# A change to a kernel

A Trainium2 kernel in raw Bass. Each change is traced through the code before it is run; then its result is given, and at the end why.

## The inputs

From the reference program:

~~~python
kernel_name = 'mk_early_fusion_d1_tok_img768_r4_7822e2'
~~~

The reference program's inputs, by name, type and shape:

~~~text
x: float32 [32, 3, 224, 224]
txt: float32 [32, 128, 192]
L0_tok_W_lin: float32 [192, 768]
L0_tok_b_lin: float32 [192]
L0_tok_cls_token: float32 [1, 192]
L0_attn_qkv_w: float32 [3, 192, 192]
L0_attn_c_proj_w: float32 [192, 192]
L0_ffn_shared_gate: float32 [192, 384]
L0_ffn_shared_up: float32 [192, 384]
L0_ffn_shared_down: float32 [384, 192]
L0_ffn_routed_gate: float32 [3, 192, 384]
L0_ffn_routed_up: float32 [3, 192, 384]
L0_ffn_routed_down: float32 [3, 384, 192]
L0_ffn_router_w: float32 [192, 3]
L0_ffn_routing_bias: float32 [3]
~~~

## The kernel

This version passes the check below. Parts that the changes do not touch are left out, as marked.

~~~python
from contextlib import ExitStack
import concourse.bass as bass
from concourse import mybir
F32 = mybir.dt.float32
F32R = mybir.dt.float32r
I32 = mybir.dt.int32
ALU = mybir.AluOpType
ACT = mybir.ActivationFunctionType
AX_X = mybir.AxisListType.X
BATCH, CHANNELS, IMAGE = 32, 3, 224
GRID = 14
PATCH = IMAGE // GRID
PATCH_DIM = CHANNELS * PATCH * PATCH
PATCHES = GRID * GRID
TXT, DIM = 128, 192
HEADS, HEAD_DIM = 12, 16
EXPERTS, INNER = 3, 384
FFNS = EXPERTS + 1
TOKENS = 1 + PATCHES + TXT
LN_EPS, RMS_EPS, ATTN_SCALE = 1e-5, 1.1920928955078125e-07, 0.12
RSQRT_MAGIC = 0x5F3759DF
RSQRT_STEPS = 11
P = 128
H = 64
KT = PATCH_DIM // P
TILES = 3
SEEN = 1 + PATCHES
SEEN1 = SEEN - P
TXT1 = P - SEEN1
REAL2 = TXT - TXT1
COLS2 = REAL2 + 1
COLS = 2 * P + COLS2
COLS1 = COLS - P
TILE_AT = [0, P, 2 * P]
TILE_COLS = [P, P, COLS2]
QK = 2 * DIM
REST = DIM - P
WIDE = DIM + REST
BLOCKS = DIM // H
PAIRS = HEADS // 2
GROUP = 4
GROUPS = HEADS // GROUP
SLOT = 32
HALF_V = DIM // 2
QV = DIM + HALF_V
P_LAST = COLS
P_MID = COLS + COLS2
P_COLS = P_MID + COLS1
W_QKV, W_PROJ = 0, 3 * DIM
W_ROWS = 4 * DIM
R_COLS = EXPERTS + EXPERTS % 2
CHUNKS = INNER // P
UNITS = FFNS * CHUNKS
SUMS = 2 * FFNS
SPLIT_AT = [0, 4, 8, 10, 11, 12]
QKV_BANK = [6, 0, 2]
N2_BANK = [3, 6, 7]
VALUE_BANK = [2, 3, 0]
K_BY_DVE = 3
KEEP_BANK = [6, 7, 0, 1]
XT_BANK, YT_BANK, EMBED_BANK, ROUTER_BANK, ROUTE_BANK, PROJ_BANK = 6, 4, 2, 0, 3, 0
SPLIT_PARTS = len(SPLIT_AT) - 1
class Signal:
    def __init__(self, sem, per_batch):
        self.sem, self.per_batch = sem, per_batch
    def at(self, batch, count):
        return self.per_batch * batch + count
def later(batch):
    return not (isinstance(batch, int) and batch == 0)
def build(nc, xp, txt, w_tok, bias, cls, w_a, w_b, w_ffn, w_route, w_down, b_router, rot_cos, rot_sin,
          mask, identity, out):
    with ExitStack() as ctx:
        def sb(name, shape, dt=F32):
            return ctx.enter_context(nc.sbuf_tensor(name, shape, dt))
        def signal(name, per_batch):
            return Signal(ctx.enter_context(nc.semaphore(name)), per_batch)
        def f32(view):
            return view.bitcast(F32)
        ident = sb("ident", [P, P])
        ident_r = sb("ident_r", [P, P], F32R)
        bias_rows = sb("bias_rows", [P, 2, DIM])
        router_bias = sb("router_bias", [R_COLS, 1])
        cos_t = sb("cos_t", [P, 2 * TILES, HEAD_DIM])
        sin_t = sb("sin_t", [P, 2 * TILES, HEAD_DIM // 2])
# ... lines 85 to 90 left out
        wf = sb("wf", [P, UNITS, BLOCKS, 2, P], F32R)
        wr = sb("wr", [P, BLOCKS, R_COLS], F32R)
        w_down_s = sb("w_down_s", [P, UNITS, DIM])
        x_s = sb("x_s", [P, KT, SEEN])
        h0 = sb("h0", [P, TILES, DIM])
        stats = sb("stats", [P, TILES, 6])
        mean_var = sb("mean_var", [P, TILES, 2])
# ... lines 98 to 122 left out
        ht = sb("ht", [P, UNITS, COLS])
# ... lines 124 to 126 left out
        ps = ctx.enter_context(nc.psum_tensor("ps", [P, 8, 512], F32))
        GATE, UP = (2, 4, 6), (3, 5, 7)
        s_const = ctx.enter_context(nc.semaphore("constants_loaded"))
        s_tok = ctx.enter_context(nc.semaphore("embed_weights_loaded"))
        s_rows = ctx.enter_context(nc.semaphore("raw_rows_loaded"))
        s_ffn = [ctx.enter_context(nc.semaphore(f"raw_ffn_{j}_loaded")) for j in range(SPLIT_PARTS)]
        s_down = ctx.enter_context(nc.semaphore("raw_down_loaded"))
        s_rows_split = ctx.enter_context(nc.semaphore("rows_split"))
        s_ffn_split = ctx.enter_context(nc.semaphore("ffn_split"))
        s_clear = ctx.enter_context(nc.semaphore("buffers_cleared"))
        s_power = ctx.enter_context(nc.semaphore("power_kept"))
        s_halve = ctx.enter_context(nc.semaphore("down_halved"))
        x_loaded = signal("x_loaded", 16)
        txt_loaded = signal("txt_loaded", 32)
        res_copied = signal("res_copied", 16)
        stored = signal("stored", 32)
        embedded = signal("embedded", 1)
        n1_turned = signal("n1_turned", 2)
# ... lines 145 to 156 left out
        n1_applied = signal("n1_applied", 1)
# ... lines 158 to 168 left out
        xt2_hi = signal("xt2_hi", BLOCKS)
        route_exp = signal("route_exp", 1)
        tanh_done = signal("tanh_done", UNITS)
        h0_ready = signal("h0_ready", 2)
        n1_moments = signal("n1_moments", 1)
        n1_root = signal("n1_root", 3)
        n1_ready = signal("n1_ready", 1)
# ... lines 176 to 194 left out
        summed = signal("summed", SUMS)
# ... lines 196 to 199 left out
        pick_chain = signal("pick_chain", 7)
        def shaped(view, dims, offset=0):
            return bass.AP(view.tensor, view.offset + offset, [list(view.ap[0]), *dims])
        def accumulator(e, t):
            return ps[0:TILE_COLS[t], (6 if e == 1 else 4) + t // 2, (t % 2) * DIM:(t % 2 + 1) * DIM]
        def qkv_part(t, at, width):
            return ps[:, QKV_BANK[t]:QKV_BANK[t] + 2, at:at + width]
# ... lines 207 to 210 left out
        raw_f = [in_ht[:, SPLIT_AT[j]:SPLIT_AT[j + 1]] for j in range(3)]
        raw_f += [shaped(spare[:], [[BLOCKS * P, 1], [P, BLOCKS], [1, P]]) for spare in (tanh_g, gated)]
        block = ctx.enter_context(nc.Block())
        def turns(engine, turn, last=BATCH - 2):
            with engine.Fori(2, last) as i:
                turn(i, True, True, True, True)
            for i in range(last, BATCH + 1):
                turn(i, i + 2 < BATCH, i + 1 < BATCH, i < BATCH, True)
        def first_turns(turn):
            turn(-1, True, True, False, False)
            turn(0, True, True, True, False)
            turn(1, True, True, True, True)
        @block.sync
        def _(sp):
            sp.dma_start(w_tok_s[:], w_tok).then_inc(s_tok, 16)
            sp.dma_start(x_s[:], xp[0]).then_inc(x_loaded.sem, 16)
            sp.dma_start(bias_rows[1:P, 0, :], bias.partition_broadcast(P - 1)).then_inc(s_const, 16)
            sp.dma_start(bias_rows[0:SEEN1, 1, :], bias.partition_broadcast(SEEN1)).then_inc(s_const, 16)
            sp.dma_start(bias_rows[0:1, 0, :], cls).then_inc(s_const, 16)
            sp.wait_ge(s_clear, 1)
            sp.dma_start(h0[SEEN1:P, 1, :], txt[0, 0:TXT1, :]).then_inc(txt_loaded.sem, 16)
            sp.dma_start(h0[0:REAL2, 2, :], txt[0, TXT1:TXT, :]).then_inc(txt_loaded.sem, 16)
            sp.dma_start(ident[:], identity).then_inc(s_const, 16)
            sp.dma_start(cos_t[:], rot_cos).then_inc(s_const, 16)
            sp.dma_start(sin_t[:], rot_sin).then_inc(s_const, 16)
            sp.dma_start(causal[:], mask).then_inc(s_const, 16)
            sp.dma_start(router_bias[:], b_router).then_inc(s_const, 16)
            sp.dma_start(raw_a, w_a).then_inc(s_rows, 16)
            sp.dma_start(raw_b, w_b).then_inc(s_rows, 16)
            sp.dma_start(raw_r, w_route).then_inc(s_rows, 16)
            for j in range(SPLIT_PARTS):
                sp.dma_start(raw_f[j], w_ffn[:, SPLIT_AT[j]:SPLIT_AT[j + 1]]).then_inc(s_ffn[j], 16)
            sp.dma_start(w_down_s[:], w_down).then_inc(s_down, 16)
            def turn(i, E, L, A, F):
                b0, b1, b2, b3 = i + 2, i + 1, i, i - 1
                if L:
                    if A:
                        sp.wait_ge(h1_ready.sem, h1_ready.at(b2, 1))
                    sp.wait_ge(h0_ready.sem, h0_ready.at(b1, 2))
                    sp.wait_ge(txt_loaded.sem, txt_loaded.at(b1, 32))
                    sp.dma_start(residual[:], h0[:]).then_inc(res_copied.sem, 16)
                if E:
                    sp.wait_ge(n1_applied.sem, n1_applied.at(b1, 1))
                    sp.wait_ge(res_copied.sem, res_copied.at(b1, 16))
                    sp.dma_start(h0[SEEN1:P, 1, :], txt[b0, 0:TXT1, :]).then_inc(txt_loaded.sem, 16)
                    sp.dma_start(h0[0:REAL2, 2, :], txt[b0, TXT1:TXT, :]).then_inc(txt_loaded.sem, 16)
                if E and not (isinstance(i, int) and b0 + 1 >= BATCH):
                    sp.wait_ge(embedded.sem, embedded.at(b0, 1))
                    sp.dma_start(x_s[:], xp[b0 + 1]).then_inc(x_loaded.sem, 16)
                if F:
                    sp.wait_ge(summed.sem, summed.at(b3, SUMS))
                    sp.dma_start(out[b3, 0:2 * P, :].rearrange("(t p) d -> p t d", p=P), o[:, 0:2, :]).then_inc(stored.sem, 16)
                    sp.dma_start(out[b3, 2 * P:TOKENS, :], o[0:REAL2, 2, :]).then_inc(stored.sem, 16)
            sp.wait_ge(embedded.sem, embedded.at(0, 1))
            sp.dma_start(x_s[:], xp[1]).then_inc(x_loaded.sem, 16)
            first_turns(turn)
            turns(sp, turn, BATCH - 3)
            sp.wait_ge(stored.sem, stored.at(BATCH - 1, 32))
        @block.tensor
        def _(pe):
            def mm(dst, lhs, rhs, first, last):
                return nc.tensor.matmul(dst, lhs, rhs, start=first, stop=last)
            def turned(dst, src, n):
                return nc.tensor.transpose(dst, src, ident[0:n, 0:n])
            def tile_cols(t):
                return slice(TILE_AT[t], TILE_AT[t] + TILE_COLS[t])
# ... lines 277 to 284 left out
            def turn_wide(half, wide, bank, done):
                for t in range(TILES):
                    n = TILE_COLS[t]
                    last = turned(ps[:, bank + half, tile_cols(t)], wide[0:n, t, half * P:half * P + P], n)
                last.then_inc(done.sem, 1)
            def embed(b):
                pe.wait_ge(x_loaded.sem, x_loaded.at(b, 16))
                for t, n in enumerate((P, SEEN1)):
                    for j in range(KT):
                        last = mm(ps[0:n, EMBED_BANK, t * DIM:(t + 1) * DIM], x_s[:, j, t * P:t * P + n],
                                  w_tok_s[:, j, :], j == 0, j == KT - 1)
                last.then_inc(embedded.sem, 1)
            def unit(k, b, L, A):
                if k == 0:
                    pe.wait_ge(xt2_hi.sem, xt2_hi.at(b, BLOCKS))
                    pe.wait_ge(xt2_lo.sem, xt2_lo.at(b, BLOCKS))
                    pe.wait_ge(route_seen.sem, route_seen.at(b, 1))
                    if L:
                        pe.wait_ge(h0_ready.sem, h0_ready.at(b + 2, 2))
                elif k == 1:
                    if later(b):
                        pe.wait_ge(summed.sem, summed.at(b - 1, SUMS))
                elif k == 2:
                    if A:
                        pe.wait_ge(qt_kept.sem, qt_kept.at(b + 1, PAIRS - 1))
                        pe.wait_ge(kt_kept2.sem, kt_kept2.at(b + 1, PAIRS - 1 - K_BY_DVE))
                else:
                    pe.wait_ge(h_ready.sem, h_ready.at(b, k - 2))
                for j in range(BLOCKS):
                    for w, x in ((0, 0), (0, 1), (1, 0)):
                        first, last = j + w + x == 0, j == BLOCKS - 1 and w == 1
                        mm(ps[:, GATE[k % 3], 0:COLS], wf[0:H, k, j, w, :], xt2[0:H, j, x, :], first, last)
                        done = mm(ps[:, UP[k % 3], 0:COLS], wf[H:P, k, j, w, :], xt2[H:P, j, x, :], first, last)
                done.then_inc(unit_done.sem, 1)
            def score(n, b):
                p = n // 2
                if n:
                    pe.wait_ge(exp_done.sem, exp_done.at(b, n))
                else:
                    pe.wait_ge(qt_kept.sem, qt_kept.at(b, PAIRS))
                    pe.wait_ge(kt_kept.sem, kt_kept.at(b, K_BY_DVE))
                    pe.wait_ge(kt_kept2.sem, kt_kept2.at(b, PAIRS - K_BY_DVE))
                for j in range(2):
                    r = slice(H * j, H * j + H)
                    if n % 2 == 0:
                        mm(ps[:, j, 0:COLS], kt[r, p, 0:P], qt[r, p, :], True, True)
                    else:
                        last = mm(ps[:, j, 0:COLS1], kt[r, p, P:2 * P], qt[r, p, P:COLS], True, True)
                if n % 2 == 0:
                    for j in range(2):
                        r = slice(H * j, H * j + H)
                        last = mm(ps[0:COLS2, j, P_LAST:P_MID], kt[r, p, tile_cols(2)], qt[r, p, tile_cols(2)], True, True)
                last.then_inc(score_done.sem, 1)
# ... lines 338 to 389 left out
            def norm2_turn(b):
                pe.wait_ge(n2_applied.sem, n2_applied.at(b, 1))
                for j in range(BLOCKS):
                    for t in range(TILES):
                        n = TILE_COLS[t]
                        x = rows[0:n, t, j].rearrange("p a d -> p (a d)")
                        last = turned(ps[:, N2_BANK[j], tile_cols(t)], x, n)
                    last.then_inc(n2_turned.sem, 1)
# ... lines 398 to 422 left out
            def route_turn(b):
                pe.wait_ge(route_exp.sem, route_exp.at(b, 1))
                for t in range(TILES):
                    n = TILE_COLS[t]
                    last = turned(ps[0:n, ROUTE_BANK, t * P:(t + 1) * P], route_e[:, tile_cols(t)], P)
                last.then_inc(route_turned.sem, 1)
            def down(e, t, b):
                if t == 0 and e == 0:
                    pe.wait_ge(h_ready.sem, h_ready.at(b, UNITS))
                for c in range(CHUNKS):
                    last = mm(accumulator(e, t), ht[:, CHUNKS * e + c, tile_cols(t)], w_down_s[:, CHUNKS * e + c, :],
                              c == 0, c == CHUNKS - 1)
                if t:
                    last.then_inc(down_done.sem, 1)
            def turn(i, E, L, A, F):
                b0, b1, b2, b3 = i + 2, i + 1, i, i - 1
                for k in range(UNITS):
                    if F:
                        unit(k, b3, L, A)
                    if A:
                        score(k, b2)
                if A:
                    for g in range(GROUPS):
                        value(g, b2, F)
                if F:
                    down(0, 0, b3)
                if A:
                    y_to_rows(b2)
                if L:
                    norm1_turn(b1, F)
                if F:
                    down(0, 1, b3)
                    down(0, 2, b3)
                if L:
                    for t in range(TILES):
                        project_qkv(t, b1, A)
                if A:
                    y_to_cols(b2, F)
                if F and L:
                    pe.wait_ge(squared.sem, squared.at(b1, 1))
                if F:
                    for t in range(TILES):
                        down(1, t, b3)
                if A and L:
                    pe.wait_ge(squared.sem, squared.at(b1, 2))
                if A:
                    project_y(b2)
                if F:
                    pe.wait_ge(summed.sem, summed.at(b3, 2))
                    for t in range(TILES):
                        down(2, t, b3)
                if L:
                    pe.wait_ge(squared.sem, squared.at(b1, 3))
                if E:
                    embed(b0)
                if F:
                    pe.wait_ge(summed.sem, summed.at(b3, 4))
                if A:
                    norm2_turn(b2)
                if F:
                    pe.wait_ge(summed.sem, summed.at(b3, 6))
                    down(3, 0, b3)
                    down(3, 1, b3)
                if A:
                    router(b2)
                if F:
                    down(3, 2, b3)
                if A:
                    route_turn(b2)
                if L:
                    for n in range(2 * PAIRS):
                        qk_turn(n, b1)
            pe.wait_ge(s_clear, 2)
            pe.wait_ge(s_tok, 16)
            embed(0)
            pe.wait_ge(s_const, 16 * 8)
            pe.wait_ge(s_rows_split, 6)
            pe.wait_ge(s_halve, 1)
            turn(-1, True, True, False, False)
            turn(0, True, True, True, False)
            pe.wait_ge(s_ffn_split, 2 * SPLIT_PARTS)
            pe.wait_ge(s_halve, 2)
            turn(1, True, True, True, True)
            turns(pe, turn)
        @block.scalar
        def _(act):
            def copy(dst, src):
                return nc.scalar.activation(dst, src, ACT.Copy)
            def scaled(dst, src, coef, t):
                return nc.scalar.activation(dst, src, ACT.Identity, bias=coef[:, 3, t:t + 1], scale=coef[:, 0, t:t + 1])
# ... lines 513 to 526 left out
            def keep_high(h, dst, bank, turned, b, done):
                act.wait_ge(turned.sem, turned.at(b, h + 1))
                copy(dst, ps[:, bank, 0:COLS]).then_inc(done.sem, 1)
            def turn(i, E, L, A, F):
                b0, b1, b2, b3 = i + 2, i + 1, i, i - 1
                for k in range(UNITS):
                    if F:
# ... lines 534 to 592 left out
                            act.wait_ge(qk_turned.sem, qk_turned.at(b1, 2 * m + 2))
                            copy(kt[:, m, :], ps[:, KEEP_BANK[(2 * m + 1) % 4], 0:COLS]).then_inc(kt_kept2.sem, 1)
            act.wait_ge(s_halve, 1)
            first_turns(turn)
            turns(act, turn)
        @block.gpsimd
        def _(pool):
            def mask_last(p, b):
                pool.wait_ge(exp_done.sem, exp_done.at(b, 2 * p + 1))
                d = probs[0:REAL2, 2 * p:2 * p + 2, P_LAST:P_MID]
                nc.gpsimd.tensor_tensor(d, d, shaped(causal[0:REAL2], [[0, 2], [1, COLS2]]), ALU.mult).then_inc(masked.sem, 1)
            def mask_full(p, b):
                pool.wait_ge(exp_done.sem, exp_done.at(b, 2 * p + 2))
                d = shaped(probs[:], [[P_COLS, 2], [P_MID, 2], [1, P]], 2 * p * P_COLS)
                nc.gpsimd.tensor_tensor(d, d, shaped(causal[:], [[0, 2], [0, 2], [1, P]]), ALU.mult).then_inc(masked.sem, 1)
            def inverse_root(b, moments, mv, coef, root, ready):
                pool.wait_ge(moments.sem, moments.at(b, 1))
                nc.gpsimd.tensor_tensor(coef[:, 1, :], mv[:, :, 1], power[:, 0, :], ALU.add).then_inc(root.sem, 1)
                pool.wait_ge(root.sem, root.at(b, 1))
                nc.gpsimd.tensor_tensor(coef[:, 0, :], coef[:, 1, :], power[:, 1, :], ALU.pow).then_inc(root.sem, 1)
                pool.wait_ge(root.sem, root.at(b, 2))
                nc.gpsimd.tensor_tensor(coef[:, 2, :], mv[:, :, 0], coef[:, 0, :], ALU.mult).then_inc(root.sem, 1)
                pool.wait_ge(root.sem, root.at(b, 3))
                nc.gpsimd.tensor_tensor(coef[:, 3, :], coef[:, 2, :], power[:, 2, :], ALU.mult).then_inc(ready.sem, 1)
            def turn(i, E, L, A, F):
                for p in range(PAIRS):
                    if A:
                        mask_last(p, i)
                        mask_full(p, i)
                    if L and p == 1:
                        inverse_root(i + 1, n1_moments, mean_var, rstd, n1_root, n1_ready)
                if A:
                    inverse_root(i, n2_moments, mean_var2, rstd2, n2_root, n2_ready)
            for n, value in enumerate((LN_EPS, -0.5, -1.0)):
                nc.gpsimd.memset(power[:, n, :], value).then_inc(s_power, 1)
            pool.wait_ge(s_power, 3)
            first_turns(turn)
            turns(pool, turn)
        @block.vector
        def _(dve):
            v = nc.vector
            def gate(k, b):
                dve.wait_ge(tanh_done.sem, tanh_done.at(b, k + 1))
                v.scalar_tensor_tensor(out=gated[:, k % 2, :], in0=tanh_g[:, k % 2, :], scalar=1.0,
                                       in1=ps[:, GATE[k % 3], 0:COLS], op0=ALU.add, op1=ALU.mult).then_inc(gate_used.sem, 1)
            def up(k, b):
                dve.wait_ge(gate_used.sem, gate_used.at(b, k + 1))
                v.tensor_tensor(ht[:, k, :], gated[:, k % 2, :], ps[:, UP[k % 3], 0:COLS], ALU.mult).then_inc(h_ready.sem, 1)
            def sum_up(n, b):
                e = n // 2
                dve.wait_ge(down_done.sem, down_done.at(b, n + 1))
                if n == 0 and later(b):
                    dve.wait_ge(stored.sem, stored.at(b - 1, 32))
                if e:
                    dve.wait_ge(summed.sem, summed.at(b, n - 1))
                for t in ((0, 1), (2,))[n % 2]:
                    c, d = TILE_COLS[t], accumulator(e, t)
                    if e == 0:
                        last = v.tensor_tensor(o[0:c, t, :], d, h1[0:c, t, :], ALU.add)
                    else:
                        last = v.scalar_tensor_tensor(out=o[0:c, t, :], in0=d, scalar=route[0:c, 6, t, e - 1:e],
                                                      in1=o[0:c, t, :], op0=ALU.mult, op1=ALU.add)
                last.then_inc(summed.sem, 1)
            def embed_sum(b):
                dve.wait_ge(embedded.sem, embedded.at(b, 1))
                if later(b):
                    dve.wait_ge(res_copied.sem, res_copied.at(b - 1, 16))
                    dve.wait_ge(n1_applied.sem, n1_applied.at(b - 1, 1))
                for t, n in enumerate((P, SEEN1)):
                    v.tensor_tensor(h0[0:n, t, :], ps[0:n, EMBED_BANK, t * DIM:(t + 1) * DIM],
                                    bias_rows[0:n, t, :], ALU.add).then_inc(h0_ready.sem, 1)
            def moments(x, st, chain, b, coef, mv, done):
                for t in range(TILES):
                    last = v.bn_stats(st[:, t, :], x[:, t, :])
                last.then_inc(chain.sem, 1)
                dve.wait_ge(chain.sem, chain.at(b, 1))
                v.tensor_copy(coef[:, 2, 0:1], st[:, 0, 0:1])
                for t in range(TILES):
                    last = v.bn_aggr(mv[:, t, :], st[:, t, :])
                last.then_inc(done.sem, 1)
            def keep_low(h, dst, hi, bank, high, b, low):
                dve.wait_ge(high.sem, high.at(b, h + 1))
                v.tensor_tensor(dst, ps[:, bank, 0:COLS], f32(hi), ALU.subtract).then_inc(low.sem, 1)
# ... lines 676 to 688 left out
            def rms_sum(t0, n, b):
                dve.wait_ge(squared.sem, squared.at(b, t0 + n))
                src = shaped(squares[:], [[TILES * DIM, 2], [HEAD_DIM, n * HEADS], [1, HEAD_DIM]], t0 * DIM)
                dst = shaped(rms[:, 1, :], [[TILES * HEADS, 2], [1, n * HEADS]], t0 * HEADS)
                v.tensor_reduce(dst, src, AX_X, ALU.add).then_inc(rms_chain.sem, 1)
# ... lines 694 to 719 left out
            def low_part(a, b):
                dve.wait_ge(qk_hi.sem, qk_hi.at(b, a + 1))
                nrm = rotated[:, a * TILES * HEADS:(a + 1) * TILES * HEADS, :]
                split = (q_split, k_split)[a]
                v.tensor_tensor(split[:, :, 1, :], nrm, f32(split[:, :, 0, :]), ALU.subtract).then_inc(qk_lo.sem, 1)
# ... lines 725 to 743 left out
            def route_sum(b):
                dve.wait_ge(route_turned.sem, route_turned.at(b, 1))
                e = shaped(ps[:], [[P, TILES], [1, EXPERTS]], ROUTE_BANK * 512)
                v.tensor_scalar(route[:, 1], e, 1.0, None, ALU.add).then_inc(route_seen.sem, 1)
# ... lines 748 to 772 left out
                    total = shaped(route[:, 4, :, 1:2], [[EXPERTS, TILES], [0, EXPERTS]])
                    last = v.tensor_tensor(route[:, 6], route[:, 5], total, ALU.mult)
                last.then_inc(pick_chain.sem, 1)
            def turn(i, E, L, A, F):
                b0, b1, b2, b3 = i + 2, i + 1, i, i - 1
                if F and later(b3):
                    sum_up(6, b3 - 1)
                    sum_up(7, b3 - 1)
                for k in range(UNITS):
                    if F:
                        gate(k, b3)
                        up(k, b3)
                    if k == 1 and L:
                        dve.wait_ge(txt_loaded.sem, txt_loaded.at(b1, 32))
                        dve.wait_ge(h0_ready.sem, h0_ready.at(b1, 2))
                        moments(h0, stats, stats_chain, b1, rstd, mean_var, n1_moments)
                if F:
                    for n in range(7):
# ... lines 791 to 831 left out
                    low_part(1, b1)
                if E:
                    embed_sum(b0)
                if A:
                    route_sum(b2)
                if L:
                    for m in range(K_BY_DVE):
# ... lines 839 to 842 left out
            v.memset(v_ones[:], 1.0)
            v.memset(row_sum[:], 1.0)
            v.memset(route_e[:], 0.0)
            dve.wait_ge(s_const, 16 * 8)
            v.tensor_scalar(router_bias[:], router_bias[:], -1.0, None, ALU.mult)
            v.tensor_copy(ident_r[:], ident[:]).then_inc(s_halve, 1)
            embed_sum(0)
# ... lines 850 to 854 left out
            v.tensor_tensor(wa_lo[:], raw_a, f32(wa_hi[:]), ALU.subtract).then_inc(s_rows_split, 1)
            v.tensor_tensor(wb[H:P], raw_b[H:P], f32(wb[H:P]), ALU.subtract).then_inc(s_rows_split, 1)
            v.tensor_tensor(wr[H:P], raw_r[H:P], f32(wr[H:P]), ALU.subtract).then_inc(s_rows_split, 1)
            turn(-1, True, True, False, False)
            for j in range(SPLIT_PARTS):
                u = slice(SPLIT_AT[j], SPLIT_AT[j + 1])
                dve.wait_ge(s_ffn[j], 16)
                v.tensor_copy(wf[:, u, :, 0, :], raw_f[j]).then_inc(s_ffn_split, 1)
                dve.wait_ge(s_ffn_split, 2 * j + 1)
                v.tensor_tensor(wf[:, u, :, 1, :], raw_f[j], f32(wf[:, u, :, 0, :]), ALU.subtract).then_inc(s_ffn_split, 1)
            dve.wait_ge(s_down, 16)
            v.tensor_scalar(w_down_s[:], w_down_s[:], 0.5, None, ALU.mult).then_inc(s_halve, 1)
            turn(0, True, True, True, False)
            turn(1, True, True, True, True)
            turns(dve, turn)
            sum_up(6, BATCH - 1)
            sum_up(7, BATCH - 1)
def kernel(x, txt, L0_tok_W_lin, L0_tok_b_lin, L0_tok_cls_token, L0_attn_qkv_w, L0_attn_c_proj_w,
           L0_ffn_shared_gate, L0_ffn_shared_up, L0_ffn_shared_down, L0_ffn_routed_gate, L0_ffn_routed_up,
           L0_ffn_routed_down, L0_ffn_router_w, L0_ffn_routing_bias):
    import numpy as np
    import concourse.bacc as bacc
    from concourse.bass_utils import run_bass_kernel_spmd
    x, txt = np.asarray(x), np.asarray(txt)
    xp = x.reshape(BATCH, CHANNELS, GRID, PATCH, GRID, PATCH).transpose(0, 1, 3, 5, 2, 4)
    xp = xp.reshape(BATCH, KT, P, PATCHES).transpose(0, 2, 1, 3)
    xp = np.concatenate([np.zeros((BATCH, P, KT, 1), np.float32), xp], axis=3)
    w_tok = np.asarray(L0_tok_W_lin).T.reshape(KT, P, DIM).transpose(1, 0, 2)
    qkv = np.asarray(L0_attn_qkv_w).transpose(2, 0, 1).reshape(DIM, 3 * DIM)
    q, k, v = qkv[:, :DIM], qkv[:, DIM:2 * DIM], qkv[:, 2 * DIM:]
    w = np.concatenate([q, v[:, :HALF_V], k, v[:, HALF_V:], np.asarray(L0_attn_c_proj_w).T], axis=1)
    w_a, w_b = w[:P], np.concatenate([w[P:], w[P:]], axis=0)
    gates = np.concatenate([np.asarray(L0_ffn_shared_gate)[None], np.asarray(L0_ffn_routed_gate)], axis=0)
    ups = np.concatenate([np.asarray(L0_ffn_shared_up)[None], np.asarray(L0_ffn_routed_up)], axis=0)
    w_ffn = np.stack([gates, ups]).reshape(2, FFNS, BLOCKS, H, CHUNKS, P).transpose(0, 3, 1, 4, 2, 5)
    w_ffn = w_ffn.reshape(P, UNITS, BLOCKS, P)
    w_route = np.concatenate([np.asarray(L0_ffn_router_w), np.zeros((DIM, R_COLS - EXPERTS), np.float32)], axis=1)
    w_route = w_route.reshape(BLOCKS, H, R_COLS).transpose(1, 0, 2)
    w_route = np.concatenate([w_route, w_route], axis=0)
    b_router = np.concatenate([np.asarray(L0_ffn_routing_bias), np.zeros(R_COLS - EXPERTS, np.float32)])
    downs = np.concatenate([np.asarray(L0_ffn_shared_down)[None], np.asarray(L0_ffn_routed_down)], axis=0)
    w_down = downs.reshape(UNITS, P, DIM).transpose(1, 0, 2)
    pos = (np.arange(P)[:, None] + P * np.arange(TILES)[None, :]).astype(np.float32)
    freqs = (np.float32(1.0 / 1024.0) ** np.linspace(0.0, 1.0, HEAD_DIM // 4, dtype=np.float32)).astype(np.float32)
    theta = pos[:, :, None] * freqs
    cos, sin = np.cos(theta).astype(np.float32), np.sin(theta).astype(np.float32)
    cos, sin = np.concatenate([cos, cos], axis=1), np.concatenate([sin, sin], axis=1)
    half_cos = np.concatenate([cos, np.ones_like(cos)], axis=2)
    rot_cos = np.concatenate([half_cos, half_cos], axis=2)
    rot_sin = np.concatenate([sin, -sin], axis=2)
    mask = np.triu(np.ones((P, P), np.float32))
    sent = {
        "xp": xp, "txt": txt, "w_tok": w_tok, "bias": np.asarray(L0_tok_b_lin).reshape(1, DIM),
        "cls": np.asarray(L0_tok_cls_token), "w_a": w_a, "w_b": w_b, "w_ffn": w_ffn,
        "w_route": w_route, "w_down": w_down,
        "b_router": b_router.reshape(R_COLS, 1),
        "rot_cos": rot_cos, "rot_sin": rot_sin, "mask": mask,
        "identity": np.eye(P, dtype=np.float32),
    }
    nc = bacc.Bacc("TRN2", target_bir_lowering=False, num_devices=1)
    arrays, args = {}, {}
    for name, a in sent.items():
        a = np.ascontiguousarray(a)
        arrays[f"in_{name}"] = a
        args[name] = nc.dram_tensor(f"in_{name}", a.shape, mybir.dt.from_np(a.dtype), kind="ExternalInput").ap()
    args["bias"] = args["bias"][0]
    out = nc.dram_tensor("out_0", (BATCH, TOKENS, DIM), F32, kind="ExternalOutput").ap()
    build(nc, out=out, **args)
    r = run_bass_kernel_spmd(nc, [arrays], core_ids=[0])
    return r.results[0]["out_0"]
~~~

## The check

Each version is built for the chip and then run in the instruction-level simulator with its race detector on. The run must end, and the outputs must be finite and agree with the reference within bounds. A version can fail by a data race, a semaphore race, a deadlock, NaN or inf, wrong values, a read of memory that it has not written, or a refusal by the build. The simulator fills memory that was never written with NaN and refuses most reads of bytes that still belong to an earlier tile.

## Change 1, to the kernel above

~~~diff
--- before.py
+++ after.py
@@ -23,6 +23,7 @@
 P = 128
 H = 64
 KT = PATCH_DIM // P
+STEPS = -(-BATCH * PATCHES // (2 * P))
 TILES = 3
 SEEN = 1 + PATCHES
 SEEN1 = SEEN - P
@@ -67,7 +68,7 @@
         return self.per_batch * batch + count
 def later(batch):
     return not (isinstance(batch, int) and batch == 0)
-def build(nc, xp, txt, w_tok, bias, cls, w_a, w_b, w_ffn, w_route, w_down, b_router, rot_cos, rot_sin,
+def build(nc, kept_rows, xp, txt, w_tok, bias, cls, w_a, w_b, w_ffn, w_route, w_down, b_router, rot_cos, rot_sin,
           mask, identity, out):
     with ExitStack() as ctx:
         def sb(name, shape, dt=F32):
@@ -78,7 +79,7 @@
             return view.bitcast(F32)
         ident = sb("ident", [P, P])
         ident_r = sb("ident_r", [P, P], F32R)
-        bias_rows = sb("bias_rows", [P, 2, DIM])
+        bias_rows = sb("bias_rows", [P, DIM])
         router_bias = sb("router_bias", [R_COLS, 1])
         cos_t = sb("cos_t", [P, 2 * TILES, HEAD_DIM])
         sin_t = sb("sin_t", [P, 2 * TILES, HEAD_DIM // 2])
@@ -91,7 +92,8 @@
         wf = sb("wf", [P, UNITS, BLOCKS, 2, P], F32R)
         wr = sb("wr", [P, BLOCKS, R_COLS], F32R)
         w_down_s = sb("w_down_s", [P, UNITS, DIM])
-        x_s = sb("x_s", [P, KT, SEEN])
+        x_s = sb("x_s", [P, 2, KT, P])
+        embed_rows = sb("embed_rows", [P, 2, DIM])
         h0 = sb("h0", [P, TILES, DIM])
         stats = sb("stats", [P, TILES, 6])
         mean_var = sb("mean_var", [P, TILES, 2])
@@ -135,9 +137,12 @@
         s_ffn_split = ctx.enter_context(nc.semaphore("ffn_split"))
         s_clear = ctx.enter_context(nc.semaphore("buffers_cleared"))
         s_power = ctx.enter_context(nc.semaphore("power_kept"))
+        s_first = ctx.enter_context(nc.semaphore("first_row_moved"))
         s_halve = ctx.enter_context(nc.semaphore("down_halved"))
         x_loaded = signal("x_loaded", 16)
         txt_loaded = signal("txt_loaded", 32)
+        hidden_loaded = signal("hidden_loaded", 32)
+        rows_stored = signal("rows_stored", 16)
         res_copied = signal("res_copied", 16)
         stored = signal("stored", 32)
         embedded = signal("embedded", 1)
@@ -169,7 +174,7 @@
         xt2_hi = signal("xt2_hi", BLOCKS)
         route_exp = signal("route_exp", 1)
         tanh_done = signal("tanh_done", UNITS)
-        h0_ready = signal("h0_ready", 2)
+        rows_added = signal("rows_added", 1)
         n1_moments = signal("n1_moments", 1)
         n1_root = signal("n1_root", 3)
         n1_ready = signal("n1_ready", 1)
@@ -200,7 +205,9 @@
         pick_chain = signal("pick_chain", 7)
         def shaped(view, dims, offset=0):
             return bass.AP(view.tensor, view.offset + offset, [list(view.ap[0]), *dims])
-        def accumulator(e, t):
+        def accumulator(e, t, E=True):
+            if e == FFNS - 1 and t < 2 and not E:
+                return ps[:, EMBED_BANK, t * DIM:(t + 1) * DIM]
             return ps[0:TILE_COLS[t], (6 if e == 1 else 4) + t // 2, (t % 2) * DIM:(t % 2 + 1) * DIM]
         def qkv_part(t, at, width):
             return ps[:, QKV_BANK[t]:QKV_BANK[t] + 2, at:at + width]
@@ -211,23 +218,26 @@
         raw_f = [in_ht[:, SPLIT_AT[j]:SPLIT_AT[j + 1]] for j in range(3)]
         raw_f += [shaped(spare[:], [[BLOCKS * P, 1], [P, BLOCKS], [1, P]]) for spare in (tanh_g, gated)]
         block = ctx.enter_context(nc.Block())
-        def turns(engine, turn, last=BATCH - 2):
-            with engine.Fori(2, last) as i:
-                turn(i, True, True, True, True)
-            for i in range(last, BATCH + 1):
-                turn(i, i + 2 < BATCH, i + 1 < BATCH, i < BATCH, True)
-        def first_turns(turn):
-            turn(-1, True, True, False, False)
-            turn(0, True, True, True, False)
-            turn(1, True, True, True, True)
+        step_rows = kept_rows.rearrange("(s t p) d -> s p t d", t=2, p=P)
+        batch_rows = kept_rows[0:BATCH * PATCHES].rearrange("(b n) d -> b n d", n=PATCHES)
+        def turns(engine, turn):
+            for i in (-1, 0, 1):
+                turn(i, True, True, True, True, i >= 0, i >= 1)
+            with engine.Fori(2, STEPS - 3) as i:
+                turn(i, True, True, True, True, True, True)
+            turn(STEPS - 3, True, True, True, True, True, True)
+            turn(STEPS - 2, True, False, True, True, True, True)
+            with engine.Fori(STEPS - 1, BATCH - 2) as i:
+                turn(i, False, False, True, True, True, True)
+            for i in range(BATCH - 2, BATCH + 1):
+                turn(i, False, False, False, i + 1 < BATCH, i < BATCH, True)
         @block.sync
         def _(sp):
             sp.dma_start(w_tok_s[:], w_tok).then_inc(s_tok, 16)
             sp.dma_start(x_s[:], xp[0]).then_inc(x_loaded.sem, 16)
-            sp.dma_start(bias_rows[1:P, 0, :], bias.partition_broadcast(P - 1)).then_inc(s_const, 16)
-            sp.dma_start(bias_rows[0:SEEN1, 1, :], bias.partition_broadcast(SEEN1)).then_inc(s_const, 16)
-            sp.dma_start(bias_rows[0:1, 0, :], cls).then_inc(s_const, 16)
+            sp.dma_start(bias_rows[:], bias.partition_broadcast(P)).then_inc(s_const, 16)
             sp.wait_ge(s_clear, 1)
+            sp.dma_start(h0[0:1, 0, :], cls).then_inc(s_const, 16)
             sp.dma_start(h0[SEEN1:P, 1, :], txt[0, 0:TXT1, :]).then_inc(txt_loaded.sem, 16)
             sp.dma_start(h0[0:REAL2, 2, :], txt[0, TXT1:TXT, :]).then_inc(txt_loaded.sem, 16)
             sp.dma_start(ident[:], identity).then_inc(s_const, 16)
@@ -241,30 +251,51 @@
             for j in range(SPLIT_PARTS):
                 sp.dma_start(raw_f[j], w_ffn[:, SPLIT_AT[j]:SPLIT_AT[j + 1]]).then_inc(s_ffn[j], 16)
             sp.dma_start(w_down_s[:], w_down).then_inc(s_down, 16)
-            def turn(i, E, L, A, F):
+            def store_rows(step):
+                sp.wait_ge(rows_added.sem, rows_added.at(step, 1))
+                sp.dma_start(step_rows[step], embed_rows[:]).then_inc(rows_stored.sem, 16)
+            def load_hidden(i, step, D):
+                b0, b1 = i + 2, i + 1
+                sp.wait_ge(n1_applied.sem, n1_applied.at(b1, 1))
+                sp.wait_ge(res_copied.sem, res_copied.at(b1, 16))
+                if D:
+                    sp.wait_ge(rows_stored.sem, rows_stored.at(step, 16))
+                sp.dma_start(h0[1:P, 0, :], batch_rows[b0, 0:P - 1, :]).then_inc(hidden_loaded.sem, 16)
+                sp.dma_start(h0[0:SEEN1, 1, :], batch_rows[b0, P - 1:PATCHES, :]).then_inc(hidden_loaded.sem, 16)
+                sp.dma_start(h0[SEEN1:P, 1, :], txt[b0, 0:TXT1, :]).then_inc(txt_loaded.sem, 16)
+                sp.dma_start(h0[0:REAL2, 2, :], txt[b0, TXT1:TXT, :]).then_inc(txt_loaded.sem, 16)
+            def turn(i, D, E, T, L, A, F):
                 b0, b1, b2, b3 = i + 2, i + 1, i, i - 1
                 if L:
                     if A:
                         sp.wait_ge(h1_ready.sem, h1_ready.at(b2, 1))
-                    sp.wait_ge(h0_ready.sem, h0_ready.at(b1, 2))
+                    sp.wait_ge(hidden_loaded.sem, hidden_loaded.at(b1, 32))
                     sp.wait_ge(txt_loaded.sem, txt_loaded.at(b1, 32))
+                    if isinstance(i, int) and b1 == 0:
+                        sp.wait_ge(s_first, 16)
                     sp.dma_start(residual[:], h0[:]).then_inc(res_copied.sem, 16)
-                if E:
-                    sp.wait_ge(n1_applied.sem, n1_applied.at(b1, 1))
-                    sp.wait_ge(res_copied.sem, res_copied.at(b1, 16))
-                    sp.dma_start(h0[SEEN1:P, 1, :], txt[b0, 0:TXT1, :]).then_inc(txt_loaded.sem, 16)
-                    sp.dma_start(h0[0:REAL2, 2, :], txt[b0, TXT1:TXT, :]).then_inc(txt_loaded.sem, 16)
-                if E and not (isinstance(i, int) and b0 + 1 >= BATCH):
+                late = isinstance(i, int) and i < 2
+                if T and not late:
+                    load_hidden(i, i + 1, D)
+                if E and not (isinstance(i, int) and b0 + 1 >= STEPS):
                     sp.wait_ge(embedded.sem, embedded.at(b0, 1))
                     sp.dma_start(x_s[:], xp[b0 + 1]).then_inc(x_loaded.sem, 16)
+                if E:
+                    store_rows(b0)
+                if T and late:
+                    load_hidden(i, i + 2, D)
                 if F:
                     sp.wait_ge(summed.sem, summed.at(b3, SUMS))
                     sp.dma_start(out[b3, 0:2 * P, :].rearrange("(t p) d -> p t d", p=P), o[:, 0:2, :]).then_inc(stored.sem, 16)
                     sp.dma_start(out[b3, 2 * P:TOKENS, :], o[0:REAL2, 2, :]).then_inc(stored.sem, 16)
             sp.wait_ge(embedded.sem, embedded.at(0, 1))
             sp.dma_start(x_s[:], xp[1]).then_inc(x_loaded.sem, 16)
-            first_turns(turn)
-            turns(sp, turn, BATCH - 3)
+            sp.wait_ge(rows_added.sem, rows_added.at(0, 1))
+            sp.dma_start(h0[1:P, 0, :], embed_rows[0:P - 1, 0, :]).then_inc(hidden_loaded.sem, 16)
+            sp.dma_start(h0[0:1, 1, :], embed_rows[P - 1:P, 0, :]).then_inc(s_first, 16)
+            sp.dma_start(h0[1:SEEN1, 1, :], embed_rows[0:SEEN1 - 1, 1, :]).then_inc(hidden_loaded.sem, 16)
+            store_rows(0)
+            turns(sp, turn)
             sp.wait_ge(stored.sem, stored.at(BATCH - 1, 32))
         @block.tensor
         def _(pe):
@@ -289,18 +320,20 @@
                 last.then_inc(done.sem, 1)
             def embed(b):
                 pe.wait_ge(x_loaded.sem, x_loaded.at(b, 16))
-                for t, n in enumerate((P, SEEN1)):
+                for t in range(2):
                     for j in range(KT):
-                        last = mm(ps[0:n, EMBED_BANK, t * DIM:(t + 1) * DIM], x_s[:, j, t * P:t * P + n],
+                        last = mm(ps[:, EMBED_BANK, t * DIM:(t + 1) * DIM], x_s[:, t, j, :],
                                   w_tok_s[:, j, :], j == 0, j == KT - 1)
                 last.then_inc(embedded.sem, 1)
-            def unit(k, b, L, A):
+            def unit(k, b, D, A):
                 if k == 0:
                     pe.wait_ge(xt2_hi.sem, xt2_hi.at(b, BLOCKS))
                     pe.wait_ge(xt2_lo.sem, xt2_lo.at(b, BLOCKS))
                     pe.wait_ge(route_seen.sem, route_seen.at(b, 1))
-                    if L:
-                        pe.wait_ge(h0_ready.sem, h0_ready.at(b + 2, 2))
+                    if D:
+                        pe.wait_ge(rows_added.sem, rows_added.at(b + 2, 1))
+                    else:
+                        pe.wait_ge(summed.sem, summed.at(b - 1, SUMS - 1))
                 elif k == 1:
                     if later(b):
                         pe.wait_ge(summed.sem, summed.at(b - 1, SUMS))
@@ -426,19 +459,22 @@
                     n = TILE_COLS[t]
                     last = turned(ps[0:n, ROUTE_BANK, t * P:(t + 1) * P], route_e[:, tile_cols(t)], P)
                 last.then_inc(route_turned.sem, 1)
-            def down(e, t, b):
+            def down(e, t, b, E=True):
                 if t == 0 and e == 0:
                     pe.wait_ge(h_ready.sem, h_ready.at(b, UNITS))
                 for c in range(CHUNKS):
-                    last = mm(accumulator(e, t), ht[:, CHUNKS * e + c, tile_cols(t)], w_down_s[:, CHUNKS * e + c, :],
+                    last = mm(accumulator(e, t, E), ht[:, CHUNKS * e + c, tile_cols(t)], w_down_s[:, CHUNKS * e + c, :],
                               c == 0, c == CHUNKS - 1)
                 if t:
                     last.then_inc(down_done.sem, 1)
-            def turn(i, E, L, A, F):
+            def turn(i, D, E, T, L, A, F):
                 b0, b1, b2, b3 = i + 2, i + 1, i, i - 1
+                if F and not later(b3):
+                    pe.wait_ge(s_ffn_split, 2 * SPLIT_PARTS)
+                    pe.wait_ge(s_halve, 2)
                 for k in range(UNITS):
                     if F:
-                        unit(k, b3, L, A)
+                        unit(k, b3, D, A)
                     if A:
                         score(k, b2)
                 if A:
@@ -475,12 +511,16 @@
                     pe.wait_ge(squared.sem, squared.at(b1, 3))
                 if E:
                     embed(b0)
-                if F:
-                    pe.wait_ge(summed.sem, summed.at(b3, 4))
+                    if F:
+                        pe.wait_ge(summed.sem, summed.at(b3, 4))
+                else:
+                    down(3, 0, b3, E)
+                    down(3, 1, b3, E)
                 if A:
                     norm2_turn(b2)
                 if F:
                     pe.wait_ge(summed.sem, summed.at(b3, 6))
+                if F and E:
                     down(3, 0, b3)
                     down(3, 1, b3)
                 if A:
@@ -495,14 +535,9 @@
             pe.wait_ge(s_clear, 2)
             pe.wait_ge(s_tok, 16)
             embed(0)
-            pe.wait_ge(s_const, 16 * 8)
+            pe.wait_ge(s_const, 16 * 7)
             pe.wait_ge(s_rows_split, 6)
             pe.wait_ge(s_halve, 1)
-            turn(-1, True, True, False, False)
-            turn(0, True, True, True, False)
-            pe.wait_ge(s_ffn_split, 2 * SPLIT_PARTS)
-            pe.wait_ge(s_halve, 2)
-            turn(1, True, True, True, True)
             turns(pe, turn)
         @block.scalar
         def _(act):
@@ -527,7 +562,7 @@
             def keep_high(h, dst, bank, turned, b, done):
                 act.wait_ge(turned.sem, turned.at(b, h + 1))
                 copy(dst, ps[:, bank, 0:COLS]).then_inc(done.sem, 1)
-            def turn(i, E, L, A, F):
+            def turn(i, D, E, T, L, A, F):
                 b0, b1, b2, b3 = i + 2, i + 1, i, i - 1
                 for k in range(UNITS):
                     if F:
@@ -593,7 +628,6 @@
                             act.wait_ge(qk_turned.sem, qk_turned.at(b1, 2 * m + 2))
                             copy(kt[:, m, :], ps[:, KEEP_BANK[(2 * m + 1) % 4], 0:COLS]).then_inc(kt_kept2.sem, 1)
             act.wait_ge(s_halve, 1)
-            first_turns(turn)
             turns(act, turn)
         @block.gpsimd
         def _(pool):
@@ -614,7 +648,7 @@
                 nc.gpsimd.tensor_tensor(coef[:, 2, :], mv[:, :, 0], coef[:, 0, :], ALU.mult).then_inc(root.sem, 1)
                 pool.wait_ge(root.sem, root.at(b, 3))
                 nc.gpsimd.tensor_tensor(coef[:, 3, :], coef[:, 2, :], power[:, 2, :], ALU.mult).then_inc(ready.sem, 1)
-            def turn(i, E, L, A, F):
+            def turn(i, D, E, T, L, A, F):
                 for p in range(PAIRS):
                     if A:
                         mask_last(p, i)
@@ -626,7 +660,6 @@
             for n, value in enumerate((LN_EPS, -0.5, -1.0)):
                 nc.gpsimd.memset(power[:, n, :], value).then_inc(s_power, 1)
             pool.wait_ge(s_power, 3)
-            first_turns(turn)
             turns(pool, turn)
         @block.vector
         def _(dve):
@@ -638,7 +671,7 @@
             def up(k, b):
                 dve.wait_ge(gate_used.sem, gate_used.at(b, k + 1))
                 v.tensor_tensor(ht[:, k, :], gated[:, k % 2, :], ps[:, UP[k % 3], 0:COLS], ALU.mult).then_inc(h_ready.sem, 1)
-            def sum_up(n, b):
+            def sum_up(n, b, E=True):
                 e = n // 2
                 dve.wait_ge(down_done.sem, down_done.at(b, n + 1))
                 if n == 0 and later(b):
@@ -646,7 +679,7 @@
                 if e:
                     dve.wait_ge(summed.sem, summed.at(b, n - 1))
                 for t in ((0, 1), (2,))[n % 2]:
-                    c, d = TILE_COLS[t], accumulator(e, t)
+                    c, d = TILE_COLS[t], accumulator(e, t, E)
                     if e == 0:
                         last = v.tensor_tensor(o[0:c, t, :], d, h1[0:c, t, :], ALU.add)
                     else:
@@ -656,11 +689,9 @@
             def embed_sum(b):
                 dve.wait_ge(embedded.sem, embedded.at(b, 1))
                 if later(b):
-                    dve.wait_ge(res_copied.sem, res_copied.at(b - 1, 16))
-                    dve.wait_ge(n1_applied.sem, n1_applied.at(b - 1, 1))
-                for t, n in enumerate((P, SEEN1)):
-                    v.tensor_tensor(h0[0:n, t, :], ps[0:n, EMBED_BANK, t * DIM:(t + 1) * DIM],
-                                    bias_rows[0:n, t, :], ALU.add).then_inc(h0_ready.sem, 1)
+                    dve.wait_ge(rows_stored.sem, rows_stored.at(b - 1, 16))
+                v.tensor_tensor(embed_rows[:], ps[:, EMBED_BANK, 0:QK].rearrange("p (t d) -> p t d", t=2),
+                                shaped(bias_rows[:], [[0, 2], [1, DIM]]), ALU.add).then_inc(rows_added.sem, 1)
             def moments(x, st, chain, b, coef, mv, done):
                 for t in range(TILES):
                     last = v.bn_stats(st[:, t, :], x[:, t, :])
@@ -773,10 +804,22 @@
                     total = shaped(route[:, 4, :, 1:2], [[EXPERTS, TILES], [0, EXPERTS]])
                     last = v.tensor_tensor(route[:, 6], route[:, 5], total, ALU.mult)
                 last.then_inc(pick_chain.sem, 1)
-            def turn(i, E, L, A, F):
+            def split_ffn():
+                for j in range(SPLIT_PARTS):
+                    u = slice(SPLIT_AT[j], SPLIT_AT[j + 1])
+                    dve.wait_ge(s_ffn[j], 16)
+                    v.tensor_copy(wf[:, u, :, 0, :], raw_f[j]).then_inc(s_ffn_split, 1)
+                    dve.wait_ge(s_ffn_split, 2 * j + 1)
+                    v.tensor_tensor(wf[:, u, :, 1, :], raw_f[j], f32(wf[:, u, :, 0, :]), ALU.subtract).then_inc(s_ffn_split, 1)
+                dve.wait_ge(s_down, 16)
+                v.tensor_scalar(w_down_s[:], w_down_s[:], 0.5, None, ALU.mult).then_inc(s_halve, 1)
+            def turn(i, D, E, T, L, A, F):
                 b0, b1, b2, b3 = i + 2, i + 1, i, i - 1
+                if isinstance(i, int) and i == 0:
+                    split_ffn()
                 if F and later(b3):
-                    sum_up(6, b3 - 1)
+                    if D:
+                        sum_up(6, b3 - 1)
                     sum_up(7, b3 - 1)
                 for k in range(UNITS):
                     if F:
@@ -784,7 +827,9 @@
                         up(k, b3)
                     if k == 1 and L:
                         dve.wait_ge(txt_loaded.sem, txt_loaded.at(b1, 32))
-                        dve.wait_ge(h0_ready.sem, h0_ready.at(b1, 2))
+                        dve.wait_ge(hidden_loaded.sem, hidden_loaded.at(b1, 32))
+                        if isinstance(i, int) and b1 == 0:
+                            dve.wait_ge(s_first, 16)
                         moments(h0, stats, stats_chain, b1, rstd, mean_var, n1_moments)
                 if F:
                     for n in range(7):
@@ -832,6 +877,8 @@
                     low_part(1, b1)
                 if E:
                     embed_sum(b0)
+                elif not (isinstance(i, int) and i == BATCH):
+                    sum_up(6, b3, E)
                 if A:
                     route_sum(b2)
                 if L:
@@ -843,7 +890,7 @@
             v.memset(v_ones[:], 1.0)
             v.memset(row_sum[:], 1.0)
             v.memset(route_e[:], 0.0)
-            dve.wait_ge(s_const, 16 * 8)
+            dve.wait_ge(s_const, 16 * 7)
             v.tensor_scalar(router_bias[:], router_bias[:], -1.0, None, ALU.mult)
             v.tensor_copy(ident_r[:], ident[:]).then_inc(s_halve, 1)
             embed_sum(0)
@@ -855,19 +902,8 @@
             v.tensor_tensor(wa_lo[:], raw_a, f32(wa_hi[:]), ALU.subtract).then_inc(s_rows_split, 1)
             v.tensor_tensor(wb[H:P], raw_b[H:P], f32(wb[H:P]), ALU.subtract).then_inc(s_rows_split, 1)
             v.tensor_tensor(wr[H:P], raw_r[H:P], f32(wr[H:P]), ALU.subtract).then_inc(s_rows_split, 1)
-            turn(-1, True, True, False, False)
-            for j in range(SPLIT_PARTS):
-                u = slice(SPLIT_AT[j], SPLIT_AT[j + 1])
-                dve.wait_ge(s_ffn[j], 16)
-                v.tensor_copy(wf[:, u, :, 0, :], raw_f[j]).then_inc(s_ffn_split, 1)
-                dve.wait_ge(s_ffn_split, 2 * j + 1)
-                v.tensor_tensor(wf[:, u, :, 1, :], raw_f[j], f32(wf[:, u, :, 0, :]), ALU.subtract).then_inc(s_ffn_split, 1)
-            dve.wait_ge(s_down, 16)
-            v.tensor_scalar(w_down_s[:], w_down_s[:], 0.5, None, ALU.mult).then_inc(s_halve, 1)
-            turn(0, True, True, True, False)
-            turn(1, True, True, True, True)
             turns(dve, turn)
-            sum_up(6, BATCH - 1)
+            sum_up(6, BATCH - 1, False)
             sum_up(7, BATCH - 1)
 def kernel(x, txt, L0_tok_W_lin, L0_tok_b_lin, L0_tok_cls_token, L0_attn_qkv_w, L0_attn_c_proj_w,
            L0_ffn_shared_gate, L0_ffn_shared_up, L0_ffn_shared_down, L0_ffn_routed_gate, L0_ffn_routed_up,
@@ -877,8 +913,9 @@
     from concourse.bass_utils import run_bass_kernel_spmd
     x, txt = np.asarray(x), np.asarray(txt)
     xp = x.reshape(BATCH, CHANNELS, GRID, PATCH, GRID, PATCH).transpose(0, 1, 3, 5, 2, 4)
-    xp = xp.reshape(BATCH, KT, P, PATCHES).transpose(0, 2, 1, 3)
-    xp = np.concatenate([np.zeros((BATCH, P, KT, 1), np.float32), xp], axis=3)
+    xp = xp.reshape(BATCH, KT, P, PATCHES).transpose(0, 3, 1, 2).reshape(BATCH * PATCHES, KT, P)
+    xp = np.concatenate([xp, np.zeros((STEPS * 2 * P - BATCH * PATCHES, KT, P), np.float32)])
+    xp = xp.reshape(STEPS, 2, P, KT, P).transpose(0, 4, 1, 3, 2)
     w_tok = np.asarray(L0_tok_W_lin).T.reshape(KT, P, DIM).transpose(1, 0, 2)
     qkv = np.asarray(L0_attn_qkv_w).transpose(2, 0, 1).reshape(DIM, 3 * DIM)
     q, k, v = qkv[:, :DIM], qkv[:, DIM:2 * DIM], qkv[:, 2 * DIM:]
@@ -919,6 +956,7 @@
         args[name] = nc.dram_tensor(f"in_{name}", a.shape, mybir.dt.from_np(a.dtype), kind="ExternalInput").ap()
     args["bias"] = args["bias"][0]
     out = nc.dram_tensor("out_0", (BATCH, TOKENS, DIM), F32, kind="ExternalOutput").ap()
-    build(nc, out=out, **args)
+    kept_rows = nc.dram_tensor("kept_rows", (STEPS * 2 * P, DIM), F32, kind="Internal").ap()
+    build(nc, kept_rows=kept_rows, out=out, **args)
     r = run_bass_kernel_spmd(nc, [arrays], core_ids=[0])
     return r.results[0]["out_0"]
~~~

### Trace

**Step 1, the diff in order.**
- `STEPS` = ceil(6272/256) = 25. `build` gains DRAM `kept_rows`, 6400 rows.
- `bias_rows` shrinks, `x_s` becomes [P,2,KT,P], and `embed_rows` is new.
- Semaphores: `s_first`, `hidden_loaded` (32) and `rows_stored` (16) are new, and `rows_added` (1) replaces `h0_ready` (2).
- `accumulator` with E false puts e=3, t<2 in bank 2.
- `turns` has flags D,E,T,L,A,F. Trips are -1,0,1; 2..21; 22; 23; 24..29; 30,31,32.
- sync: `cls` goes straight into `h0`. `store_rows` and `load_hidden` are new, and batch 0 comes from `embed_rows`.
- tensor: `embed` uses full tiles, `unit` waits change, `down(3, 0/1)` moves earlier when E is false, and the `summed` 4 wait sits under `if E`.
- vector: `embed_sum` writes `embed_rows`, `split_ffn` moves into turn 0, and `sum_up(6)` moves when E is false.
- host: `xp` is packed by row.

**Step 2, host layout and operands.** `xp` goes to (B, 196, 6, 128), is padded to 6400 rows, reshaped (25,2,128,6,128) and transposed to (25, pixel, 2, 6, row). That equals `x_s` [128,2,6,128]. `x_s[:, t, j, :]` is a 128x128 stationary operand, and the output columns 0:384 fit one bank. In `embed_sum` the output is [128,2,192], with one PSUM input and one SBUF input whose broadcast is a free-axis step of 0. VectorE may take one PSUM tensor, so the operands are legal. SBUF grows by 1416 + 1536 - 768 = 2184 bytes per partition; the total cannot be formed from the printed lines.

**Step 3, are all rows stored before a load reads them?** Non-late turn i loads batch i+2 after `rows_stored.at(i+1, 16)`, so steps 0..i+1 are in DRAM.
- i=2: batch 4 ends at row 979; steps 0..3 give 1024 rows. Enough, and the margin grows by 60 per turn.
- Late turns wait for step i+2. Batch 1 needs 392 of 512, batch 2 needs 588 of 768, batch 3 needs 784 of 1024.
- i=23 waits for step 24, stored in turn 22. With D false the same queue has already met that wait.

The store of step 4 starts at row 1024, clear of batch 4's load. The DMA rule that a dependent DMA needs the first one's full semaphore is kept by `sp.wait_ge(rows_stored.sem, ...)`.

**Step 4, batch 0.** SEEN1 = 69. Patches 0..126 go to `h0[1:128,0]`, patch 127 to `h0[0,1]`, and 128..195 (68 rows) to `h0[1:69,1]`. Later batches place 127 and 69 rows. Two DMAs raise `hidden_loaded` to exactly 32, and the third has `s_first`. Can `embed_sum(1)` overwrite `embed_rows` while these DMAs read? Its own waits name only `embedded` and `rows_stored`. However, turn -1 on the vector engine reaches k=1 with L true and waits `hidden_loaded.at(0, 32)` and `s_first` 16 beforehand. Those lines close the question.

**Step 5, does the class row survive, and is it there in time?** DMAs on `s_const` number bias, cls, ident, cos, sin, causal and router_bias: 7, matching `16 * 7`. The sync queue copies `residual` without waiting on `s_const`. It did wait `rows_added.at(0, 1)`, raised by `embed_sum(0)`, which follows the vector wait for 112. Later loads start at partition 1 of tile 0. The norm1 writer is partly left out, but the residual copy never waits for `n1_applied`, which fits a read-only `h0`. The `s_clear` writes are left out.

**Step 6, removed waits of `embed_sum`.** `n1_applied` and `res_copied` of b-1 are gone from vector. The writer of `h0` is now `load_hidden`, which waits for both. The next `moments` writes `stats`, `mean_var` and one column of `rstd`. It first waits `hidden_loaded.at(b1, 32)`, whose DMA followed `n1_applied` of the previous batch, so the earlier readers are ordered. `embed_rows` reuse is ordered by `rows_stored.at(b - 1, 16)`.

**Step 7, is there a cycle?** Sync turn i ends on `summed.at(b3, 8)`, supplied at the head of vector turn i+1. Vector turn i+1 needs at k=1 batch i+2, already issued before that end wait, in both late and normal order. Late turn -1: `store_rows(1)` needs `embed_sum(1)`, which needs `rows_stored` 16 from before the loop. `xp[2]` is issued before that store. Last E turn, 22: b0=24, and b0+1=25 skips the load. No cycle appears in the printed lines.

**Step 8, bank 2 over the change of mode.**
- Turn 22: embed(24) in bank 2, normal accumulators.
- Turn 23: vector performs `sum_up(6,21)` from bank 4, as D is true. `unit(0,22)` waits `rows_added` for step 24. After `squared.at(b1, 3)`, `down(3,0/1,22)` writes bank 2 where embed would have been, and `sum_up(6,22,False)` reads it.
- Turn 24: `unit(0,23)` waits `summed.at(22, 7)`, then writes bank 2. Vector skips 6 and performs 7.
- Turn 31: L is false, but bank 2's unit data was consumed by `h_ready` 12. The value reader is partly left out.
- Turn 32: the closing `sum_up(6, 31, False)` matches.

`down_done` still rises t=1, then t=2, giving 7 and 8. `down(3,2)` reuses bank 5 after `summed` 6. The t=1 start clears bits of the finished t=0 group only.

**Step 9, the missing `summed` 4.** With E false, `norm2_turn` has no printed wait for `summed.at(b3, 4)`, yet N2_BANK is [3,6,7] and e=1 accumulates in 6 and 7. Is `sum_up(3)` ordered before it? The remaining gate is `n2_applied.at(b2, 1)`, which follows vector `moments` of norm2. If vector runs sums 2 and 3 before that work, the gate covers the reads. `down(1)` precedes `project_y` on tensor, which makes that order natural, but the vector sequence is left out. This place stays open.

**Step 10, start-up waits.** `s_ffn_split` 10 and `s_halve` 2 are waited in turn 1 only, where b3 is the int 0, before `unit`. `split_ffn` runs in turn 0 ahead of its body, the old position. Turn 0 has no unit wait, so bank 2's embed(1) could meet `value`. `score(0)` waits `kt_kept`, and vector raises that after `embed_sum(1)`.

**Step 11, weighing.** No certain fault follows from the printed lines. The riskiest new access is the bank-6/7 write of `norm2_turn` with E false, closed only through `pe.wait_ge(n2_applied.sem, n2_applied.at(b, 1))` and unseen vector order; failure there would be a data race. The riskiest fully printed access, the DRAM round trip, closes on `rows_stored.at(step, 16)`. The forecast is a pass.

Verdict before the run: it passes the check (chance of passing: 77 in 100).

### Result

The version passed the check. It also gave the right result on a Trainium2 chip.

## Why change 1 passed

A near version deadlocked:

~~~text
DeadlockException: Deadlock detected!
simulate(): machine quiescent with 42 timeline(s) still parked — deadlock:
  core 0 I-3058: parked on SemWait { wait: SyncWait { sync_type: semaphore, id: 172, ant_name: Some("h_ready"), wait_mode: sem_ge_reg, wait_value: None, wait_reg: Some("PE_tmp_3055") }, receive_overhead_ns: 29 }
  core 0 I-3075: parked
~~~

From that version to this one:

~~~diff
--- before.py
+++ after.py
@@ -255,11 +255,9 @@
                 sp.wait_ge(rows_added.sem, rows_added.at(step, 1))
                 sp.dma_start(step_rows[step], embed_rows[:]).then_inc(rows_stored.sem, 16)
-            def load_hidden(i, step):
+            def load_hidden(i, step, D):
                 b0, b1 = i + 2, i + 1
                 sp.wait_ge(n1_applied.sem, n1_applied.at(b1, 1))
                 sp.wait_ge(res_copied.sem, res_copied.at(b1, 16))
-                if not isinstance(step, int):
-                    sp.wait_ge(rows_stored.sem, rows_stored.at(step, 16))
-                elif step < STEPS:
+                if D:
                     sp.wait_ge(rows_stored.sem, rows_stored.at(step, 16))
                 sp.dma_start(h0[1:P, 0, :], batch_rows[b0, 0:P - 1, :]).then_inc(hidden_loaded.sem, 16)
@@ -279,5 +277,5 @@
                 late = isinstance(i, int) and i < 2
                 if T and not late:
-                    load_hidden(i, i + 1)
+                    load_hidden(i, i + 1, D)
                 if E and not (isinstance(i, int) and b0 + 1 >= STEPS):
                     sp.wait_ge(embedded.sem, embedded.at(b0, 1))
@@ -286,5 +284,5 @@
                     store_rows(b0)
                 if T and late:
-                    load_hidden(i, i + 2)
+                    load_hidden(i, i + 2, D)
                 if F:
                     sp.wait_ge(summed.sem, summed.at(b3, SUMS))
~~~

The easiest place to break was the guard on the DRAM read. Only steps 0 to 24 are stored, so `rows_stored` ends at 25 × 16 = 400. `load_hidden(i, i + 1, D)` still runs in the second loop, `engine.Fori(STEPS - 1, BATCH - 2)`, i = 24 to 29. There `if D:` drops the wait. The last wait on the counter is at turn 23, for step 24: 16 × 24 + 16 = 400, which turn 22's store supplies.

The near version waited whenever `not isinstance(step, int)`. In that loop the step is a register expression, so the `step < STEPS` test was never reached. At i = 24 it waited for 16 × 25 + 16 = 416, which no DMA supplies.

The message shows I-3058 parked on `h_ready` with `sem_ge_reg` and `PE_tmp_3055`, a wait in a loop. Likely chain: sync parks before loading batch 26, vector parks at `k == 1` on `txt_loaded`, no further `up` raises `h_ready`, and the tensor engine parks in `unit`. The printed part does not name the sync wait. The rule comes from the code: a wait above all increments ever issued never ends.

The trace in hindsight. Step 3 decided it: steps 0 to 24 are stored, turn 23 waits for the last one, and with D false no new wait is needed. Its row counts recount correctly: 980 of 1024 for batch 4, and a margin growing by 60 per turn. It did not state the total of 400 against a possible 416, though that is the near version's fault. Step 9 left `norm2_turn` without a printed `summed` 4 wait, resting on left-out vector lines; the simulator with its race detector reported nothing there, and the chip run gave the right result, which by itself proves no order. The space total in step 2 and the seen-in-part `value` reader in step 8 also caused no failure.

To carry over. When a loop is split because a producer ends before its consumer, compute the producer's final semaphore value and compare it with every wait in the later loop. A Python `isinstance` guard does not bound a wait whose index is a loop register.
